# Patch embedding, selective state-space scan and two gated MLPs

A Trainium2 kernel in raw Bass, and a series of changes to it. Each change is traced through the code, then its result is given.

The kernel works on two halves of the batch, T = 320 tokens each, and `schedule()` lays out slots that pair one scan unit (8 channel tiles times 4 quarters, 32 units per half) with a few projection, norm or MLP steps; while the second half is scanned, the MLPs of the first half run as the paired steps. Per unit, Pool fills an `hs` slot in `input_term`, the scalar engine fills a `da` slot in `decay`, the vector engine runs `scan` and `times_c`, and the tensor engine broadcasts C into `cps`. Quarters of the first half are summed by identity matmuls into `work[NG - 1]`, those of the second half by vector adds into `acc`. MLP weights stream into `wraw` and are split into high and low parts in `ws` by the scalar engine and by Pool or the vector engine. Each engine walks the same slot list, some kinds of step one or two slots late, and counting semaphores order every buffer and PSUM bank.

## The inputs

The reference program's inputs, by name, type and shape:

~~~text
x: float32 [64, 750, 1]
L0_tok_W: float32 [512, 128]
L0_tok_b: float32 [512]
L0_attn_rms1_w: float32 [512]
L0_attn_in_proj_w: float32 [2688, 512]
L0_attn_dt_proj_w: float32 [1024, 128]
L0_attn_dt_proj_b: float32 [1024]
L0_attn_A_log: float32 [1024, 16]
L0_attn_D_skip: float32 [1024]
L0_attn_out_proj_w: float32 [512, 1024]
L0_attn_rms2_w: float32 [512]
L0_attn_gate_w: float32 [2048, 512]
L0_attn_up_w: float32 [2048, 512]
L0_attn_down_w: float32 [512, 2048]
L0_ffn_w_gate: float32 [2048, 512]
L0_ffn_w_up: float32 [2048, 512]
L0_ffn_w_down: float32 [512, 2048]
~~~

## The kernel

This version passes the check below.

~~~python
from contextlib import ExitStack
import concourse.bass as bass
from concourse import mybir
F32 = mybir.dt.float32
F32R = mybir.dt.float32r
ALU = mybir.AluOpType
ACT = mybir.ActivationFunctionType
P = 128
BATCH, SERIES = 64, 750
PATCH, HOP = 128, 64
STEPS = (SERIES // HOP) - 1
D = 512
DI = 1024
XB = 256
NS = 16
HID = 2048
EPS = 1e-5
NCH = 2
CB = BATCH // NCH
T = CB * STEPS
KD = D // P
KI = DI // P
HT = HID // P
NQ = 4
QU = NS // NQ
UNITS = KI * QU
BANK = 512
IN_DT, IN_X, IN_B, IN_CZ = 0, 1, 3, 5
IN_TILES = 5 + 2 * KI
IN_GROUPS = [(0, 5), (5, 9), (9, 13), (13, 17), (17, 21)]
S_TOKB, S_DTB, S_DSKIP, S_W1, S_W2 = 0, 4, 12, 20, 24
S_ALOG = 28
S_PICKX = S_ALOG + KI * NS
S_IDENT = S_PICKX + P
S_COLS = S_IDENT + P
NH, NB, ND, NC, NG = 4, 3, 2, 2, 4
HALVED = (1, 3)
WSLOT = 2 * D
DVE_SHARE = 6
NRAW, NW = 4, 3
HH = HT // 2
SPLITS = 4 * (HH + KD)
LOADS = KD + SPLITS
def a_steps(c):
    norm = [("tok", c), ("ln1_mean", c), ("ln1_var", c), ("rms1", c)]
    tiles = [[("dtp", c, m), ("xs", c, m), ("in_c", c, m), ("in_z", c, m)] for m in range(KI)]
    first = [("in_dt", c), ("in_b", c, 0), ("in_x", c, 0), ("in_b", c, 1), ("in_x", c, 1)]
    return norm, first, tiles
def m_steps(c):
    s = [("out", c, o) for o in range(KD)] + [("rms2", c)]
    for mlp in range(2):
        if mlp == 1:
            s += [("ln2_mean", c), ("ln2_var", c)]
        for half in range(2):
            s += [("gu", c, mlp, half, j) for j in range(HH)] + [("down", c, mlp, half, o) for o in range(KD)]
    return s
def schedule():
    norm0, first0, tiles0 = a_steps(0)
    norm1, first1, tiles1 = a_steps(1)
    dtp, xs, in_c, in_z = tiles0[0]
    slots = [(None, norm0 + first0[0:3] + [dtp, xs, in_c, in_z]), (None, first0[3:])]
    bg = [half for t in tiles0[1:] for half in (t[0::2], t[1::2])]
    bg += [norm1[0:2], norm1[2:3], norm1[3:4], first1]
    bg += [half for t in tiles1[:KI - 1] for half in (t[0::2], t[1::2])]
    assert len(bg) == UNITS
    slots += list(enumerate(bg))
    steps = m_steps(0)
    dtp, xs, in_c, in_z = tiles1[KI - 1]
    first = [[in_c, in_z] + steps[0:1], steps[1:2] + [dtp], steps[2:3], steps[3:4] + [xs], steps[4:5]]
    rest, left = steps[5:], UNITS - len(first)
    for u, bg in enumerate(first):
        slots.append((UNITS + u, bg))
    for u in range(left):
        slots.append((UNITS + len(first) + u, rest[len(rest) * u // left:len(rest) * (u + 1) // left]))
    slots.append((None, m_steps(1)))
    return slots
MIXFROM = 36
LATE = ("dtp", "xs", "in_c", "in_z", "out")
def late(slots, lag):
    def lag_of(i, s):
        return lag if i == 1 or (s[0] in LATE and slots[i][0] is not None) else 0
    return [(unit, [s for j in range(max(0, i - lag), i + 1) for s in slots[j][1] if lag_of(j, s) == i - j])
            for i, (unit, _) in enumerate(slots)]
def work_bank_uses():
    uses, counts, turn, banks = {}, [0] * NG, 0, NG - 1
    for unit, steps in schedule():
        if unit == UNITS:
            banks, turn = NG, NG - 1
        for s in steps:
            names = {"tok": [("tok", s[1], k) for k in range(KD)],
                     "gu": [(s, "gate"), (s, "up")]}.get(s[0], [s])
            for n in names:
                b = turn % banks
                uses[n] = (b, counts[b])
                counts[b] += 1
                turn += 1
    return uses
def build(nc, patches, tok_w, small, pick, w_in, w_dt, w_stream, out):
    slots = schedule()
    uses = work_bank_uses()
    silus = {s: i for i, s in enumerate(s for _, steps in slots for s in steps if s[0] in ("in_z", "gu"))}
    readers = [s for _, steps in slots for s in steps if s[0] in ("out", "gu", "down")]
    load_of = {s: i for i, s in enumerate(readers)}
    split_loads = [i for i, s in enumerate(readers) if s[0] != "out"]
    split_of = {readers[i]: k for k, i in enumerate(split_loads)}
    c_dram = nc.dram_tensor("c_rows", (NCH * KI, 2, P, T), F32, kind="Internal").ap()
    b_dram = nc.dram_tensor("b_rows", (NCH, XB, T), F32, kind="Internal").ap()
    with ExitStack() as ctx:
        def sb(name, shape, dtype=F32):
            return ctx.enter_context(nc.sbuf_tensor(name, shape, dtype))
        def sem(name):
            return ctx.enter_context(nc.semaphore(name))
        sm = sb("sm", [P, S_COLS])
        a_neg = sb("a_neg", [P, KI * NS])
        mean_w = sb("mean_w", [P, P])
        pick_c = sb("pick_c", [P, NQ * P], F32R)
        h = sb("h", [P, NCH, KD, T])
        a = sb("a", [P, NCH, KD, T])
        sq = sb("sq", [P, KD, T])
        xv = sq[:, 0:2, :]
        bs = sq[:, 2:4, :]
        rstd_ln = sb("rstd_ln", [P, T])
        rstd = sb("rstd", [P, T])
        dt = sb("dt", [P, KI, T])
        xf = sb("xf", [P, KI, T])
        z = sb("z", [P, KI, T])
        yg = sb("yg", [P, KI, T])
        c_part = sb("c_part", [P, 2, T], F32R)
        c_st = sb("c_st", [P, NC, 2, T], F32R)
        pair = sb("pair", [P, 2, T])
        sp_u, sp_l = pair[:, 0, :], pair[:, 1, :]
        gt = pair
        sp_e = sb("sp_e", [P, T])
        gs = sp_e
        th = sb("th", [P, 2, T])
        dtx = sb("dtx", [P, 2, T])
        bb = sb("bb", [P, NB, NQ * T])
        da = sb("da", [P, ND, NQ * T])
        hs = sb("hs", [P, NH, NQ, T])
        acc = sb("acc", [P, 2, T])
        ysum = sb("ysum", [P, T])
        eps_col = sb("eps_col", [P, 1])
        eps_ap = eps_col[:, :]
        with ExitStack() as prep:
            def sb_prep(name, shape):
                return prep.enter_context(nc.sbuf_tensor(name, shape, F32))
            pat = sb_prep("pat", [P, NCH, T])
            tokw = sb_prep("tokw", [P, D])
            win = sb_prep("win", [P, IN_TILES, D])
            wdt = sb_prep("wdt", [P, DI])
            hn = sb_prep("hn", [P, KD, T])
            dti = sb_prep("dti", [P, T])
            pick_in = sb_prep("pick_in", [P, NQ * P])
        wraw = sb("wraw", [P, NRAW, WSLOT])
        ws = sb("ws", [P, NW, 2, WSLOT], F32R)
        hn2 = sb("hn2", [P, 2, KD, T], F32R)
        gated = sb("gated", [P, 2, HH, T], F32R)
        work = [ctx.enter_context(nc.psum_tensor(f"work{i}", [P, BANK], F32)) for i in range(NG)]
        cps = [ctx.enter_context(nc.psum_tensor(f"c_bcast{i}", [P, 2, BANK], F32)) for i in range(2)]
        pat_loaded, tokw_loaded, small_loaded = sem("pat_loaded"), sem("tokw_loaded"), sem("small_loaded")
        win_loaded = [sem(f"win_loaded{g}") for g in range(len(IN_GROUPS))]
        wdt_loaded = sem("wdt_loaded")
        w_loaded = [sem(f"w_loaded{i}") for i in range(NRAW)]
        w_hi_done, w_lo_pool, w_lo_dve = sem("w_hi_done"), sem("w_lo_pool"), sem("w_lo_dve")
        c_hi_done, c_lo_done, c_stored = sem("c_hi_done"), sem("c_lo_done"), sem("c_stored")
        c_loaded = [sem(f"c_loaded{i}") for i in range(NC)]
        pick_loaded, pick_done = sem("pick_loaded"), sem("pick_done")
        hn2_hi, hn2_lo = sem("hn2_hi"), sem("hn2_lo")
        gated_raw, gated_hi, gated_lo = sem("gated_raw"), sem("gated_hi"), sem("gated_lo")
        bb_loaded = [sem(f"bb_loaded{i}") for i in range(NB)]
        b_stored = sem("b_stored")
        out_stored = sem("out_stored")
        consts_done = sem("consts_done")
        a_neg_exp = sem("a_neg_exp")
        a_neg_done = sem("a_neg_done")
        bank_full = [sem(f"bank_full{i}") for i in range(NG)]
        bank_free = [sem(f"bank_free{i}") for i in range(NG)]
        h_done = sem("h_done")
        centered = sem("centered")
        sq_done = sem("sq_done")
        ln_done = sem("ln_done")
        rstd_done = sem("rstd_done")
        norm_done = sem("norm_done")
        dti_done, xv_done, bs_done = sem("dti_done"), sem("xv_done"), sem("bs_done")
        sp_act = sem("sp_act")
        halved_done, h_summed, sum_done, sum_read = sem("halved_done"), sem("h_summed"), sem("sum_done"), sem("sum_read")
        sp_rest, sp_small = sem("sp_rest"), sem("sp_small")
        dt_ready, x_ready, z_ready = sem("dt_ready"), sem("x_ready"), sem("z_ready")
        th_done, th_used = sem("th_done"), sem("th_used")
        dtx_done, dbx_done, da_done, da_zeroed = sem("dtx_done"), sem("dbx_done"), sem("da_done"), sem("da_zeroed")
        scan_done, h_used, y_done = sem("scan_done"), sem("h_used"), sem("y_done")
        c_full, c_free = sem("c_full"), sem("c_free")
        res_done = sem("res_done")
        h1_done, final_done = sem("h1_done"), sem("final_done")
        dve_chain = sem("dve_chain")
        def bank(name):
            return work[uses[name][0]][:, 0:T]
        def full(eng, name):
            name = (name, "up") if name[0] == "gu" else name
            b, n = uses[name]
            eng.wait_ge(bank_full[b], n + 1)
        def free_of(name):
            return bank_free[uses[name][0]]
        def small_ap(col, i):
            return sm[:, col + i:col + i + 1]
        def norm_index(name, c):
            return [("ln1", 0), ("rms1", 0), ("ln1", 1), ("rms1", 1), ("rms2", 0), ("ln2", 0), ("rms2", 1),
                    ("ln2", 1)].index((name, c))
        def ln_index(name, c):
            return [("ln1", 0), ("ln1", 1), ("ln2", 0), ("ln2", 1)].index((name, c))
        def tile_of(s):
            return HH * (4 * s[1] + 2 * s[2] + s[3]) + s[4]
        def down_step(half, o):
            return ("down", half // 4, half // 2 % 2, half % 2, o)
        def mlp_norm(c, mlp):
            return 2 * c + mlp
        def on_dve(k):
            return k % DVE_SHARE == DVE_SHARE - 1
        def low_part(eng, k):
            n = len([i for i in range(k + 1) if on_dve(i) == on_dve(k)])
            eng.wait_ge(w_lo_dve if on_dve(k) else w_lo_pool, n)
        def splits_at(s):
            if s[0] == "out":
                return range(SPLITS * s[1], SPLITS * s[1] + NW - 1) if s[2] == KD - 1 else []
            if s in split_of and split_of[s] % SPLITS < SPLITS - NW + 1:
                return [split_of[s] + NW - 1]
            return []
        block = ctx.enter_context(nc.Block())
        @block.sync
        def _(sp):
            sp.dma_start(pat[:, :, :], patches).then_inc(pat_loaded, 16)
            sp.dma_start(tokw[:, :], tok_w).then_inc(tokw_loaded, 16)
            sp.dma_start(sm[:, :], small).then_inc(small_loaded, 16)
            sp.dma_start(pick_in[:, :], pick).then_inc(pick_loaded, 16)
            for g, (lo, hi) in enumerate(IN_GROUPS):
                sp.dma_start(win[:, lo:hi, :], w_in[:, lo:hi, :]).then_inc(win_loaded[g], 16)
                if g == 0:
                    sp.dma_start(wdt[:, :], w_dt).then_inc(wdt_loaded, 16)
            def load_b(u):
                c, m, q = u // UNITS, u % UNITS // QU, u % QU
                if u >= NB:
                    sp.wait_ge(dbx_done, u - NB + 1)
                if u % UNITS in (0, UNITS // 2):
                    sp.wait_ge(b_stored, 16 * (2 * c + 2 * m // KI + 1))
                rows = b_dram[c].rearrange("(g n) t -> g (n t)", n=NS)
                for g in range(2):
                    src = rows[2 * m + g:2 * m + g + 1, q * NQ * T:(q + 1) * NQ * T].to_broadcast([64, NQ * T])
                    sp.dma_start(bb[64 * g:64 * g + 64, u % NB, :], src).then_inc(bb_loaded[u % NB], 16)
            def load_c(t):
                sp.wait_ge(c_stored, 16 * (t + 1))
                if t >= NC:
                    sp.wait_ge(c_full, 2 * QU * (t - NC + 1))
                for odd in range(2):
                    for part in range(2):
                        src = c_dram[t, part].rearrange("(k o r) t -> o r k t", o=2, r=32)[odd]
                        lo = 64 * odd + 32 * part
                        sp.dma_start(c_st[lo:lo + 32, t % NC, :, :].bitcast(F32), src).then_inc(c_loaded[t % NC], 16)
            def load_w(i):
                if i >= len(readers):
                    return
                if i == 0:
                    full(sp, ("in_z", 1, 0))
                if i >= NRAW:
                    if readers[i - NRAW][0] == "out":
                        full(sp, readers[i - NRAW])
                    else:
                        low_part(sp, split_of[readers[i - NRAW]])
                sp.dma_start(wraw[:, i % NRAW, :], w_stream[i % LOADS]).then_inc(w_loaded[i % NRAW], 16)
            for unit, steps in late(slots, 1):
                if unit is not None and unit + NB - 1 < NCH * UNITS:
                    load_b(unit + NB - 1)
                for s in steps:
                    if s[0] == "in_b":
                        c, i = s[1:]
                        sp.wait_ge(bs_done, 2 * c + i + 1)
                        sp.dma_start(b_dram[c, i * P:(i + 1) * P, :], bs[:, i, :]).then_inc(b_stored, 16)
                        if c + i == 0:
                            for u in range(NB - 1):
                                load_b(u)
                    if s == ("in_c", 0, 0):
                        load_c(0)
                    if s == ("in_z", 1, 0):
                        for i in range(NRAW):
                            load_w(i)
                    if s in load_of and load_of[s] >= 1:
                        load_w(load_of[s] + NRAW - 1)
                if unit is not None and unit % QU == QU // 2 and unit // QU + 1 < NCH * KI:
                    load_c(unit // QU + 1)
            for c in range(NCH):
                for o in range(KD):
                    sp.wait_ge(final_done, KD * c + o + 1)
                    sp.dma_start(out[o * P:(o + 1) * P, c * T:(c + 1) * T], h[:, c, o, :]).then_inc(out_stored, 16)
            sp.wait_ge(out_stored, 16 * NCH * KD)
        @block.gpsimd
        def _(pool):
            nc.gpsimd.memset(da[:, :, :], 0.0).then_inc(da_zeroed, 1)
            def split_low(k):
                pool.wait_ge(w_hi_done, k + 1)
                nc.gpsimd.tensor_tensor(ws[:, k % NW, 1, :], wraw[:, split_loads[k] % NRAW, :],
                                        ws[:, k % NW, 0, :].bitcast(F32), ALU.subtract).then_inc(w_lo_pool, 1)
            def input_term(u):
                c, m, q = u // UNITS, u % UNITS // QU, u % QU
                t = c * KI + m
                if q == 0:
                    pool.wait_ge(dt_ready, t + 1)
                    pool.wait_ge(x_ready, t + 1)
                    if t >= 2:
                        pool.wait_ge(dbx_done, QU * (t - 1))
                    nc.gpsimd.tensor_tensor(dtx[:, t % 2, :], dt[:, m, :], xf[:, m, :], ALU.mult).then_inc(dtx_done, 1)
                    pool.wait_ge(dtx_done, t + 1)
                pool.wait_ge(bb_loaded[u % NB], 32 * (u // NB + 1))
                if u >= NH:
                    if u - NH < UNITS:
                        pool.wait_ge(h_summed, u - NH + 1)
                    else:
                        pool.wait_ge(h_used, u - NH - UNITS + 1)
                nc.gpsimd.tensor_tensor(hs[:, u % NH, :, :], dtx[:, t % 2, :].unsqueeze(1).to_broadcast([P, NQ, T]),
                                        bb[:, u % NB, :].rearrange("p (n t) -> p n t", t=T),
                                        ALU.mult).then_inc(dbx_done, 1)
            def softplus(c, m):
                i = KI * c + m
                pool.wait_ge(sp_rest, i + 1)
                nc.gpsimd.tensor_tensor(sp_u[:, :], sp_u[:, :], sp_l[:, :], ALU.add).then_inc(sp_small, 1)
                pool.wait_ge(sp_small, i + 1)
                nc.gpsimd.tensor_tensor(dt[:, m, :], dt[:, m, :], sp_u[:, :], ALU.add).then_inc(dt_ready, 1)
            for unit, steps in late(slots, 2):
                if unit is not None:
                    input_term(unit)
                for s in steps:
                    if s[0] == "dtp":
                        softplus(s[1], s[2])
                    for k in splits_at(s):
                        if not on_dve(k):
                            split_low(k)
        @block.scalar
        def _(act):
            tables = [""]
            def log_tables():
                if tables[0] != "log":
                    nc.scalar.preload_act_table_set("natural_log_exp_and_others")
                    tables[0] = "log"
            log_tables()
            act.wait_ge(small_loaded, 16)
            nc.scalar.activation(a_neg[:, :], sm[:, S_ALOG:S_ALOG + KI * NS], ACT.Exp).then_inc(a_neg_exp, 1)
            def decay(u):
                c, m, q = u // UNITS, u % UNITS // QU, u % QU
                if u == 0:
                    act.wait_ge(da_zeroed, 1)
                    act.wait_ge(a_neg_done, 1)
                act.wait_ge(dt_ready, c * KI + m + 1)
                if u >= ND:
                    act.wait_ge(scan_done, u - ND + 1)
                src = dt[:, m, :].rearrange("p (b t) -> p b t", t=STEPS)[:, :, 1:]
                for i in range(NQ):
                    dst = da[:, u % ND, i * T:(i + 1) * T].rearrange("p (b t) -> p b t", t=STEPS)[:, :, 1:]
                    n = m * NS + q * NQ + i
                    last = nc.scalar.activation(dst, src, ACT.Exp, scale=a_neg[:, n:n + 1])
                last.then_inc(da_done, 1)
            def split_high(k):
                i = split_loads[k]
                act.wait_ge(w_loaded[i % NRAW], 16 * (i // NRAW + 1))
                if k >= NW:
                    full(act, readers[split_loads[k - NW]])
                nc.scalar.copy(ws[:, k % NW, 0, :], wraw[:, i % NRAW, :]).then_inc(w_hi_done, 1)
            def hn2_high(c, mlp):
                n, v = mlp_norm(c, mlp), norm_index(("rms2", "ln2")[mlp], c)
                if n >= 1:
                    full(act, ("gu", (n - 1) // 2, (n - 1) % 2, 1, HH - 1))
                for k in range(KD):
                    act.wait_ge(norm_done, KD * v + k + 1)
                    nc.scalar.copy(hn2[:, 0, k, :], sq[:, k, :]).then_inc(hn2_hi, 1)
            def gated_high(n):
                act.wait_ge(gated_raw, n + 1)
                if n % HH == 0 and n >= HH:
                    full(act, down_step(n // HH - 1, KD - 1))
                nc.scalar.copy(gated[:, 0, n % HH, :], gt[:, n % 2, :]).then_inc(gated_hi, 1)
            def squares(x, v, written, count):
                log_tables()
                stored = {2: 2, 4: 4}.get(v, 0)
                if stored:
                    act.wait_ge(b_stored, 16 * stored)
                for k in range(KD):
                    act.wait_ge(written, KD * count + k + 1)
                    nc.scalar.activation(sq[:, k, :], x[:, k, :], ACT.Square).then_inc(sq_done, 1)
            def inverse_root(name, v):
                full(act, name)
                nc.scalar.activation(rstd_ln[:, :], bank(name), ACT.Ln, bias=eps_ap).then_inc(free_of(name), 1)
                act.wait_ge(free_of(name), uses[name][1] + 1)
                if v >= 1:
                    act.wait_ge(norm_done, KD * v)
                nc.scalar.activation(rstd[:, :], rstd_ln[:, :], ACT.Exp, scale=-0.5).then_inc(rstd_done, 1)
            def step(s):
                kind, c = s[0], s[1]
                if kind == "tok":
                    for k in range(KD):
                        full(act, ("tok", c, k))
                        nc.scalar.activation(h[:, c, k, :], bank(("tok", c, k)), ACT.Identity,
                                             bias=small_ap(S_TOKB, k)).then_inc(free_of(("tok", c, k)), 1)
                        act.wait_ge(free_of(("tok", c, k)), uses[("tok", c, k)][1] + 1)
                        act.sem_inc(h_done, 1)
                elif kind == "ln1_var":
                    squares(a[:, c, :, :], norm_index("ln1", c), centered, ln_index("ln1", c))
                    inverse_root(s, norm_index("ln1", c))
                elif kind == "rms1":
                    squares(a[:, c, :, :], norm_index("rms1", c), norm_done, norm_index("ln1", c))
                    inverse_root(s, norm_index("rms1", c))
                elif kind == "rms2":
                    squares(a[:, c, :, :], norm_index("rms2", c), res_done, c)
                    inverse_root(s, norm_index("rms2", c))
                    hn2_high(c, 0)
                elif kind == "ln2_var":
                    squares(a[:, c, :, :], norm_index("ln2", c), centered, ln_index("ln2", c))
                    inverse_root(s, norm_index("ln2", c))
                    hn2_high(c, 1)
                elif kind == "in_c":
                    t = KI * c + s[2]
                    if t >= 1:
                        act.wait_ge(c_stored, 16 * t)
                    full(act, s)
                    nc.scalar.copy(c_part[:, 0, :], bank(s)).then_inc(c_hi_done, 1)
                elif kind in ("in_dt", "in_x", "in_b", "xs"):
                    dst, done = {"in_dt": lambda: (dti[:, :], dti_done), "in_x": lambda: (xv[:, s[2], :], xv_done),
                                 "in_b": lambda: (bs[:, s[2], :], bs_done), "xs": lambda: (xf[:, s[2], :], x_ready)}[kind]()
                    if kind == "xs" and c >= 1:
                        act.wait_ge(y_done, KI * (c - 1) + s[2] + 1)
                    full(act, s)
                    nc.scalar.copy(dst, bank(s)).then_inc(done, 1)
                    act.wait_ge(done, {"in_dt": c + 1, "in_x": 2 * c + s[-1] + 1, "in_b": 2 * c + s[-1] + 1}.get(
                        kind, KI * c + s[-1] + 1))
                    act.sem_inc(free_of(s), 1)
                elif kind == "in_z":
                    silu(s, s)
                elif kind == "dtp":
                    m = s[2]
                    i = KI * c + m
                    if c >= 1:
                        act.wait_ge(y_done, KI * (c - 1) + m + 1)
                    log_tables()
                    if i >= 1:
                        act.wait_ge(dt_ready, i)
                    full(act, s)
                    nc.scalar.activation(dt[:, m, :], bank(s), ACT.Relu, bias=small_ap(S_DTB, m))
                    nc.scalar.activation(sp_u[:, :], bank(s), ACT.Abs, bias=small_ap(S_DTB, m)).then_inc(free_of(s), 1)
                    act.wait_ge(free_of(s), uses[s][1] + 1)
                    nc.scalar.activation(sp_u[:, :], sp_u[:, :], ACT.Exp, scale=-1.0).then_inc(sp_act, 1)
                    act.wait_ge(sp_act, 2 * i + 1)
                    nc.scalar.activation(sp_l[:, :], sp_u[:, :], ACT.Ln, bias=1.0).then_inc(sp_act, 1)
                elif kind == "gu":
                    silu(s, (s, "gate"))
                    n, j = tile_of(s), s[4]
                    if j >= 1:
                        gated_high(n - 1)
                    if j == HH - 1:
                        gated_high(n)
            def silu(s, name):
                i = silus[s]
                full(act, name)
                if i >= 2:
                    act.wait_ge(th_used, i - 1)
                tables[0] = "tanh"
                nc.scalar.activation(th[:, i % 2, :], bank(name), ACT.Tanh, scale=0.5).then_inc(th_done, 1)
            def store_c(t):
                act.wait_ge(c_lo_done, t + 1)
                act.dma_start(c_dram[t].rearrange("i p t -> p i t"), c_part[:, :, :].bitcast(F32)).then_inc(c_stored, 16)
            act_slots = late(slots, 1)
            for i, (unit, steps) in enumerate(act_slots):
                if unit == 0:
                    decay(0)
                if unit is not None and unit + 1 < NCH * UNITS:
                    decay(unit + 1)
                for s in act_slots[i - 1][1] if i else []:
                    if s[0] == "in_c":
                        store_c(KI * s[1] + s[2])
                for s in steps:
                    for k in splits_at(s):
                        split_high(k)
                    step(s)
        @block.vector
        def _(dve):
            chain = [0]
            def link(ins):
                chain[0] += 1
                ins.then_inc(dve_chain, 1)
                dve.wait_ge(dve_chain, chain[0])
            nc.vector.memset(eps_ap, EPS)
            nc.vector.memset(mean_w[:, :], 1.0 / D).then_inc(consts_done, 1)
            dve.wait_ge(pick_loaded, 16)
            nc.vector.tensor_copy(pick_c[:, :], pick_in[:, :]).then_inc(pick_done, 1)
            dve.wait_ge(a_neg_exp, 1)
            nc.vector.tensor_scalar(a_neg[:, :], a_neg[:, :], -1.0, None, ALU.mult).then_inc(a_neg_done, 1)
            def scan(u):
                flat = hs[:, u % NH, :, :].rearrange("p n t -> p (n t)")
                dve.wait_ge(dbx_done, u + 1)
                dve.wait_ge(da_done, u + 1)
                nc.vector.tensor_tensor_scan(flat, da[:, u % ND, :], flat, 0.0, ALU.mult, ALU.add).then_inc(scan_done, 1)
            def times_c(u):
                dve.wait_ge(scan_done, u + 1)
                for half in range(2):
                    pair = hs[:, u % NH, 2 * half:2 * half + 2, :]
                    dve.wait_ge(c_full, 2 * u + half + 1)
                    nc.vector.tensor_tensor(pair, pair, cps[half][:, :, 0:T], ALU.mult).then_inc(c_free, 1)
            def add_states(u):
                c, m, q = u // UNITS, u % UNITS // QU, u % QU
                slot = hs[:, u % NH, :, :]
                dve.wait_ge(c_free, 2 * u + 2)
                if c == 0:
                    if q in HALVED:
                        nc.vector.tensor_tensor(slot[:, 0:2, :], slot[:, 0:2, :], slot[:, 2:4, :],
                                                ALU.add).then_inc(halved_done, 1)
                elif q == 0:
                    nc.vector.tensor_tensor(acc[:, :, :], slot[:, 0:2, :], slot[:, 2:4, :], ALU.add).then_inc(h_used, 1)
                else:
                    link(nc.vector.tensor_tensor(acc[:, :, :], acc[:, :, :], slot[:, 0:2, :], ALU.add))
                    nc.vector.tensor_tensor(acc[:, :, :], acc[:, :, :], slot[:, 2:4, :], ALU.add).then_inc(h_used, 1)
                if c == 1:
                    dve.wait_ge(h_used, u - UNITS + 1)
                    if q == QU - 1:
                        link(nc.vector.tensor_tensor(ysum[:, :], acc[:, 0, :], acc[:, 1, :], ALU.add))
                        if m == KI - 1:
                            gate_y(c, m, ysum[:, :])
            def gate_y(c, m, total):
                t = KI * c + m
                dve.wait_ge(x_ready, t + 1)
                if c == 0:
                    dve.wait_ge(sum_done, t + 1)
                nc.vector.scalar_tensor_tensor(out=ysum[:, :], in0=xf[:, m, :], scalar=small_ap(S_DSKIP, m),
                                               in1=total, op0=ALU.mult, op1=ALU.add).then_inc(sum_read, 1)
                dve.wait_ge(sum_read, t + 1)
                dve.wait_ge(z_ready, t + 1)
                if c >= 1:
                    full(dve, ("out", c - 1, KD - 1))
                nc.vector.scalar_tensor_tensor(out=yg[:, m, :], in0=ysum[:, :], scalar=0.5, in1=z[:, m, :],
                                               op0=ALU.mult, op1=ALU.mult).then_inc(y_done, 1)
            def center(name, src, dst, done):
                full(dve, name)
                for k in range(KD):
                    nc.vector.tensor_tensor(dst[:, k, :], src[:, k, :], bank(name), ALU.subtract).then_inc(centered, 1)
                dve.wait_ge(centered, KD * done)
                dve.sem_inc(free_of(name), 1)
            def silu2(s, name, dst, done):
                i = silus[s]
                dve.wait_ge(th_done, i + 1)
                return nc.vector.scalar_tensor_tensor(out=dst, in0=th[:, i % 2, :], scalar=1.0, in1=bank(name),
                                                      op0=ALU.add, op1=ALU.mult)
            def step(s):
                kind, c = s[0], s[1]
                if kind == "ln1_mean":
                    center(s, h[:, c, :, :], a[:, c, :, :], ln_index("ln1", c) + 1)
                elif kind == "ln2_mean":
                    dve.wait_ge(h1_done, KD * (c + 1))
                    center(s, h[:, c, :, :], a[:, c, :, :], ln_index("ln2", c) + 1)
                elif kind in ("ln1_var", "ln2_var"):
                    name = kind[0:3]
                    dst = a[:, c, :, :] if name == "ln1" else sq[:, :, :]
                    dve.wait_ge(rstd_done, norm_index(name, c) + 1)
                    for k in range(KD):
                        nc.vector.tensor_tensor(dst[:, k, :], a[:, c, k, :], rstd[:, :], ALU.mult).then_inc(norm_done, 1)
                    if name == "ln2":
                        hn2_low(c, 1)
                elif kind in ("rms1", "rms2"):
                    dve.wait_ge(rstd_done, norm_index(kind, c) + 1)
                    if (kind, c) == ("rms1", 1):
                        full(dve, ("in_z", 0, KI - 1))
                    dst, w = (hn, S_W1) if kind == "rms1" else (sq, S_W2)
                    for k in range(KD):
                        nc.vector.scalar_tensor_tensor(out=dst[:, k, :], in0=a[:, c, k, :], scalar=small_ap(w, k),
                                                       in1=rstd[:, :], op0=ALU.mult, op1=ALU.mult).then_inc(norm_done, 1)
                    if kind == "rms2":
                        hn2_low(c, 0)
                elif kind == "in_c":
                    t = KI * c + s[2]
                    dve.wait_ge(c_hi_done, t + 1)
                    nc.vector.tensor_tensor(c_part[:, 1, :], bank(s), c_part[:, 0, :].bitcast(F32),
                                            ALU.subtract).then_inc(c_lo_done, 1)
                    dve.wait_ge(c_lo_done, t + 1)
                    dve.sem_inc(free_of(s), 1)
                elif kind == "in_z":
                    if c >= 1:
                        dve.wait_ge(y_done, KI * (c - 1) + s[2] + 1)
                    silu2(s, s, z[:, s[2], :], None).then_inc(z_ready, 1)
                    dve.wait_ge(z_ready, KI * c + s[2] + 1)
                    dve.sem_inc(free_of(s), 1)
                    dve.sem_inc(th_used, 1)
                elif kind == "dtp":
                    i = KI * c + s[2]
                    dve.wait_ge(sp_act, 2 * i + 2)
                    link(nc.vector.tensor_scalar(sp_e[:, :], sp_u[:, :], 1.0, -1.0, ALU.add, ALU.add))
                    nc.vector.tensor_tensor(sp_u[:, :], sp_u[:, :], sp_e[:, :], ALU.subtract).then_inc(sp_rest, 1)
                elif kind == "out":
                    full(dve, s)
                    nc.vector.tensor_tensor(a[:, c, s[2], :], a[:, c, s[2], :], bank(s), ALU.add).then_inc(res_done, 1)
                    dve.wait_ge(res_done, KD * c + s[2] + 1)
                    dve.sem_inc(free_of(s), 1)
                elif kind == "gu":
                    n, j = tile_of(s), s[4]
                    if n == 0:
                        dve.wait_ge(dt_ready, NCH * KI)
                    link(silu2(s, (s, "gate"), gs[:, :], None))
                    dve.sem_inc(free_of((s, "gate")), 1)
                    dve.sem_inc(th_used, 1)
                    full(dve, s)
                    if n >= 2:
                        dve.wait_ge(gated_lo, n - 1)
                    nc.vector.scalar_tensor_tensor(out=gt[:, n % 2, :], in0=gs[:, :], scalar=0.5, in1=bank((s, "up")),
                                                   op0=ALU.mult, op1=ALU.mult).then_inc(gated_raw, 1)
                    if j >= 1:
                        gated_low(n - 1)
                    dve.wait_ge(gated_raw, n + 1)
                    dve.sem_inc(free_of((s, "up")), 1)
                    if j == HH - 1:
                        gated_low(n)
                elif kind == "down":
                    mlp, half, o = s[2], s[3], s[4]
                    full(dve, s)
                    into = a if mlp == 0 else h
                    ins = nc.vector.tensor_tensor(into[:, c, o, :], into[:, c, o, :], bank(s), ALU.add)
                    if (mlp, half) == (1, 1):
                        ins.then_inc(final_done, 1)
                        dve.wait_ge(final_done, KD * c + o + 1)
                    else:
                        link(ins)
                    dve.sem_inc(free_of(s), 1)
                    if (mlp, half) == (0, 1):
                        nc.vector.tensor_tensor(h[:, c, o, :], h[:, c, o, :], a[:, c, o, :], ALU.add).then_inc(h1_done, 1)
            def split_low(k):
                dve.wait_ge(w_hi_done, k + 1)
                nc.vector.tensor_tensor(ws[:, k % NW, 1, :], wraw[:, split_loads[k] % NRAW, :],
                                        ws[:, k % NW, 0, :].bitcast(F32), ALU.subtract).then_inc(w_lo_dve, 1)
            def gated_low(n):
                dve.wait_ge(gated_hi, n + 1)
                nc.vector.tensor_tensor(gated[:, 1, n % HH, :], gt[:, n % 2, :], gated[:, 0, n % HH, :].bitcast(F32),
                                        ALU.subtract).then_inc(gated_lo, 1)
            def hn2_low(c, mlp):
                n = mlp_norm(c, mlp)
                for k in range(KD):
                    dve.wait_ge(hn2_hi, KD * n + k + 1)
                    nc.vector.tensor_tensor(hn2[:, 1, k, :], sq[:, k, :], hn2[:, 0, k, :].bitcast(F32),
                                            ALU.subtract).then_inc(hn2_lo, 1)
            for unit, steps in late(slots, 1):
                pieces = []
                if unit is not None:
                    pieces = [lambda u=unit: scan(u), lambda u=unit: times_c(u), lambda u=unit: add_states(u)]
                    if unit % QU == 0 and 0 < unit <= UNITS:
                        pieces.append(lambda m=unit // QU - 1: gate_y(0, m, work[NG - 1][:, 0:T]))
                    if unit % QU == 0 and unit > UNITS:
                        pieces.insert(2, lambda m=unit // QU - KI - 1: gate_y(1, m, ysum[:, :]))
                todo = []
                for s in steps:
                    todo.append(lambda s=s: step(s))
                    todo += [lambda k=k: split_low(k) for k in splits_at(s) if on_dve(k)]
                mix = pieces + todo
                if unit is not None and unit >= MIXFROM:
                    mix = sum(([p] + todo[i:i + 1] for i, p in enumerate(pieces)), []) + todo[len(pieces):]
                for f in mix:
                    f()
        @block.tensor
        def _(pe):
            def product(name, pairs):
                b, n = uses[name]
                if n >= 1:
                    pe.wait_ge(bank_free[b], n)
                elif b == NG - 1:
                    pe.wait_ge(sum_read, KI)
                for k, (w, x, *ready) in enumerate(pairs):
                    if ready:
                        pe.wait_ge(*ready)
                    last = nc.tensor.matmul(work[b][:, 0:T], w, x, start=(k == 0), stop=(k == len(pairs) - 1))
                last.then_inc(bank_full[b], 1)
            def c_broadcast(u):
                c, m, q = u // UNITS, u % UNITS // QU, u % QU
                t = KI * c + m
                if u == 0:
                    pe.wait_ge(pick_done, 1)
                pe.wait_ge(c_loaded[t % NC], 64 * (t // NC + 1))
                for half in range(2):
                    if u >= 1:
                        pe.wait_ge(c_free, 2 * (u - 1) + half + 1)
                    for i in range(2):
                        lo = (2 * half + i) * P
                        rows = slice(64 * (q % 2), 64 * (q % 2) + 64)
                        last = nc.tensor.matmul(cps[half][:, i, 0:T], pick_c[rows, lo:lo + P],
                                                c_st[rows, t % NC, q // 2, :], start=True, stop=True)
                    last.then_inc(c_full, 1)
            def state_sum(u):
                m, q = u // QU, u % QU
                if q == 0 and m >= 1:
                    pe.wait_ge(sum_read, m)
                if q in HALVED:
                    pe.wait_ge(halved_done, len(HALVED) * m + HALVED.index(q) + 1)
                else:
                    pe.wait_ge(c_free, 2 * u + 2)
                states = NQ // 2 if q in HALVED else NQ
                for i in range(states):
                    last = nc.tensor.matmul(work[NG - 1][:, 0:T], sm[:, S_IDENT:S_IDENT + P], hs[:, u % NH, i, :],
                                            start=(q == 0 and i == 0), stop=(q == QU - 1 and i == states - 1))
                    if i < states - 1:
                        continue
                    last.then_inc(h_summed, 1)
                if q == QU - 1:
                    pe.wait_ge(h_summed, u + 1)
                    pe.sem_inc(sum_done, 1)
            def split_products(w, x, *ready):
                return [(w[i], x[j], *ready) for i, j in ((0, 0), (0, 1), (1, 0))]
            def split_weights(s, i):
                return [ws[:, split_of[s] % NW, part, i * P:(i + 1) * P] for part in range(2)]
            def step(s):
                kind, c = s[0], s[1]
                if kind == "tok":
                    if c == 0:
                        pe.wait_ge(pat_loaded, 16)
                        pe.wait_ge(tokw_loaded, 16)
                    for k in range(KD):
                        product(("tok", c, k), [(tokw[:, k * P:(k + 1) * P], pat[:, c, :])])
                elif kind in ("ln1_mean", "ln2_mean"):
                    if kind == "ln1_mean":
                        pe.wait_ge(consts_done, 1)
                    written = h_done if kind == "ln1_mean" else h1_done
                    product(s, [(mean_w[:, :], h[:, c, k, :], written, KD * c + k + 1) for k in range(KD)])
                elif kind in ("ln1_var", "ln2_var", "rms1", "rms2"):
                    v = norm_index(kind[0:3] if kind[0] == "l" else kind, c)
                    product(s, [(mean_w[:, :], sq[:, k, :], sq_done, KD * v + k + 1) for k in range(KD)])
                elif kind in ("in_dt", "in_x", "in_b", "in_c", "in_z"):
                    t = {"in_dt": IN_DT, "in_x": IN_X + s[-1], "in_b": IN_B + s[-1], "in_c": IN_CZ + 2 * s[-1],
                         "in_z": IN_CZ + 2 * s[-1] + 1}[kind]
                    v = norm_index("rms1", c)
                    if c == 0:
                        for g, (lo, hi) in enumerate(IN_GROUPS):
                            if lo == t:
                                pe.wait_ge(win_loaded[g], 16)
                    product(s, [(win[:, t, k * P:(k + 1) * P], hn[:, k, :], norm_done, KD * v + k + 1) for k in range(KD)])
                elif kind == "dtp":
                    if c == 0 and s[2] == 0:
                        pe.wait_ge(wdt_loaded, 16)
                    pe.wait_ge(dti_done, c + 1)
                    product(s, [(wdt[:, s[2] * P:(s[2] + 1) * P], dti[:, :])])
                elif kind == "xs":
                    m = s[2]
                    if c == 0 and m == 0:
                        pe.wait_ge(small_loaded, 16)
                    pe.wait_ge(xv_done, 2 * c + m // 4 + 1)
                    rows = slice(32 * (m % 4), 32 * (m % 4) + 32)
                    product(s, [(sm[rows, S_PICKX:S_PICKX + P], xv[rows, m // 4, :])])
                elif kind == "out":
                    i = load_of[s]
                    pe.wait_ge(w_loaded[i % NRAW], 16 * (i // NRAW + 1))
                    product(s, [(wraw[:, i % NRAW, m * P:(m + 1) * P], yg[:, m, :], y_done, KI * c + m + 1)
                                for m in range(KI)])
                elif kind == "gu":
                    n = mlp_norm(c, s[2])
                    low_part(pe, split_of[s])
                    for i, part in enumerate(("gate", "up")):
                        product((s, part), [p for k in range(KD) for p in
                                            split_products(
                                                split_weights(s, KD * i + k), [hn2[:, j, k, :] for j in range(2)],
                                                hn2_lo, KD * n + k + 1)])
                elif kind == "down":
                    done = HH * (4 * c + 2 * s[2] + s[3])
                    low_part(pe, split_of[s])
                    product(s, [p for k in range(HH) for p in
                                split_products(split_weights(s, k), [gated[:, j, k, :] for j in range(2)], gated_lo, done + k + 1)])
            for unit, steps in slots:
                if unit is not None:
                    c_broadcast(unit)
                    if 0 < unit <= UNITS:
                        state_sum(unit - 1)
                for s in steps:
                    step(s)
def kernel(**inputs):
    import numpy as np
    import concourse.bacc as bacc
    from concourse.bass_utils import run_bass_kernel_spmd
    g = {k: np.asarray(v) for k, v in inputs.items()}
    f = np.float32
    def cols(v, n):
        return v.reshape(n, P).T
    x = g["x"][:, :, 0]
    starts = [i * HOP for i in range(STEPS)]
    assert starts[-1] + PATCH <= SERIES < starts[-1] + HOP + PATCH
    pat = np.stack([x[:, s:s + PATCH] for s in starts], 1).reshape(BATCH * STEPS, PATCH).T
    pat = pat.reshape(P, NCH, T)
    wi = g["L0_attn_in_proj_w"]
    z0, x0, b0, c0, d0 = 0, DI, DI + XB, DI + 2 * XB, 2 * DI + 2 * XB
    starts = [d0, x0, x0 + P, b0, b0 + P]
    for m in range(KI):
        starts += [c0 + m * P, z0 + m * P]
    by_state = np.arange(P).reshape(P // NS, NS).T.ravel()
    order = {s: (s + by_state if c0 <= s < c0 + DI else s + np.arange(P)) for s in starts}
    w_in = np.stack([wi[order[s]].T.reshape(KD, P, P).transpose(1, 0, 2).reshape(P, D) for s in starts], 1)
    row, ch = np.arange(P)[:, None] % 32, np.arange(P)[None, :]
    pick_x = (row == 16 * (ch // 64) + ch % 16).astype(f)
    pick_c = np.concatenate([row == (P // NS) * i + ch // 16 for i in range(NQ)], 1).astype(f)
    small = np.concatenate([
        cols(g["L0_tok_b"], KD), cols(g["L0_attn_dt_proj_b"], KI), cols(g["L0_attn_D_skip"], KI),
        cols(g["L0_attn_rms1_w"], KD), cols(g["L0_attn_rms2_w"], KD),
        g["L0_attn_A_log"].reshape(KI, P, NS).transpose(1, 0, 2).reshape(P, KI * NS), pick_x, np.eye(P, dtype=f)], 1)
    def mlp(gate, up, down):
        gt = gate.T.reshape(KD, P, HT, P).transpose(2, 1, 0, 3).reshape(HT, P, D)
        ut = up.T.reshape(KD, P, HT, P).transpose(2, 1, 0, 3).reshape(HT, P, D)
        gu = np.concatenate([gt, ut], 2)
        dn = down.reshape(KD, P, 2, HH, P).transpose(2, 0, 4, 3, 1).reshape(2, KD, P, WSLOT)
        return [gu[:HH], dn[0], gu[HH:], dn[1]]
    wo = g["L0_attn_out_proj_w"].reshape(KD, P, KI, P).transpose(0, 3, 2, 1).reshape(KD, P, WSLOT)
    w_stream = np.concatenate([wo] + mlp(g["L0_attn_gate_w"], g["L0_attn_up_w"], g["L0_attn_down_w"])
                           + mlp(g["L0_ffn_w_gate"], g["L0_ffn_w_up"], g["L0_ffn_w_down"]), 0)
    arrays = {
        "patches": pat, "tok_w": g["L0_tok_W"].T, "small": small, "pick": pick_c, "w_in": w_in, "w_dt": g["L0_attn_dt_proj_w"].T,
        "w_stream": w_stream}
    arrays = {k: np.ascontiguousarray(v) for k, v in arrays.items()}
    nc = bacc.Bacc("TRN2", target_bir_lowering=False, num_devices=1)
    aps = [nc.dram_tensor(k, v.shape, mybir.dt.from_np(v.dtype), kind="ExternalInput").ap() for k, v in arrays.items()]
    out = nc.dram_tensor("out", (D, BATCH * STEPS), F32, kind="ExternalOutput").ap()
    build(nc, *aps, out)
    r = run_bass_kernel_spmd(nc, [arrays], core_ids=[0])
    return np.ascontiguousarray(r.results[0]["out"].T).reshape(BATCH, STEPS, D)
~~~

## The check

Each version is built for the chip and then run in the instruction-level simulator with its race detector on. The run must end, and the outputs must be finite and agree with the reference within bounds. A version can fail by a data race (a PSUM bank conflict among them), a semaphore race, a deadlock, NaN or inf, wrong values, a read of memory that it has not written, or a refusal by the build. The simulator fills memory that was never written with NaN and refuses most reads of bytes that still belong to an earlier tile.

## Change 1, to the kernel above

~~~diff
--- before.py
+++ after.py
@@ -324,14 +324,17 @@
                 pool.wait_ge(sp_small, i + 1)
                 nc.gpsimd.tensor_tensor(dt[:, m, :], dt[:, m, :], sp_u[:, :], ALU.add).then_inc(dt_ready, 1)
             for unit, steps in late(slots, 2):
-                if unit is not None:
-                    input_term(unit)
-                for s in steps:
+                first = 1 if unit is not None and unit > UNITS + 4 else 0
+                for i, s in enumerate(steps):
+                    if i == first and unit is not None:
+                        input_term(unit)
                     if s[0] == "dtp":
                         softplus(s[1], s[2])
                     for k in splits_at(s):
                         if not on_dve(k):
                             split_low(k)
+                if unit is not None and len(steps) <= first:
+                    input_term(unit)
         @block.scalar
         def _(act):
             tables = [""]
@@ -472,9 +475,9 @@
                     if s[0] == "in_c":
                         store_c(KI * s[1] + s[2])
                 for s in steps:
+                    step(s)
                     for k in splits_at(s):
                         split_high(k)
-                    step(s)
         @block.vector
         def _(dve):
             chain = [0]
~~~

On the scalar engine, split_high now follows step(s), and on Pool, input_term moves behind the first step's work in units above UNITS + 4. Two things are to be checked: whether the w_hi_done count that split_low awaits ahead of input_term can arrive without any scan that input_term feeds, and whether input_term runs exactly once per unit for every length of steps.

`rest` spreads 50 steps over 27 units, so unit 41 gets `rest[7:9]`: gate/up tile 7 (j = 7) and the first down step. `splits_at` gives that tile k = 7 + 2 = 9, and 9 % 6 is 3, so Pool splits it. With `first` = 1, Pool issues `split_low(9)` ahead of `input_term(41)`, and it waits for w_hi_done of 10.

The tenth increment is `split_high(9)`, now behind `step(s)`. At `j == HH - 1` that step ends in `gated_high(n)`, which waits for gated_raw of 8, the vector engine's write of `gt` for tile 7. From MIXFROM on the vector engine runs scan(41) before that step, and scan(41) waits for dbx_done of 42, raised by `input_term(41)`. That call stands behind `split_low(9)`, so the circle is closed. Units 38 to 40 escape: their first tiles are 1, 3 and 5, and `gated_high(n - 1)` asks for a tile of the slot before.

`i == first` fires at index 0 or 1, and `len(steps) <= first` covers shorter lists, so input_term is placed once per unit. The engines stall in slot 41.

Verdict: it deadlocks.

Result: the version deadlocked.

~~~text
DeadlockException: Deadlock detected!
simulate(): machine quiescent with 19 timeline(s) still parked — deadlock:
  Core 0: PL waits for ACT, ACT waits for DVE, DVE waits for PL.
  Core 0: PL is stuck at I-835 (TensorTensor, kernel.py:299): w_hi_done (Sem113) is 9 and must be >= 10. ACT I-1894 (TensorCopy, kernel.py:367) would add 1, but comes 2 instructions after I-1891, where ACT is stuck; 86 more instructions would add to it.
  Core 0: ACT is stuck at I-1891 (TensorCopy, kernel.py:379): gated_raw (Sem125) is 7 and must be >= 8. DVE I-3495 (TensorScalarPtr, kernel.py:607) w
~~~

## Change 2, to the kernel above

~~~diff
--- before.py
+++ after.py
@@ -34,7 +34,8 @@
 S_IDENT = S_PICKX + P
 S_COLS = S_IDENT + P
 NH, NB, ND, NC, NG = 4, 3, 2, 2, 4
-HALVED = (1, 3)
+HALVED = (0, 3)
+HALVED_POOL = 1
 WSLOT = 2 * D
 DVE_SHARE = 6
 NRAW, NW = 4, 3
@@ -183,6 +184,7 @@
         norm_done = sem("norm_done")
         dti_done, xv_done, bs_done = sem("dti_done"), sem("xv_done"), sem("bs_done")
         sp_act = sem("sp_act")
+        halved_pool = sem("halved_pool")
         halved_done, h_summed, sum_done, sum_read = sem("halved_done"), sem("h_summed"), sem("sum_done"), sem("sum_read")
         sp_rest, sp_small = sem("sp_rest"), sem("sp_small")
         dt_ready, x_ready, z_ready = sem("dt_ready"), sem("x_ready"), sem("z_ready")
@@ -323,9 +325,16 @@
                 nc.gpsimd.tensor_tensor(sp_u[:, :], sp_u[:, :], sp_l[:, :], ALU.add).then_inc(sp_small, 1)
                 pool.wait_ge(sp_small, i + 1)
                 nc.gpsimd.tensor_tensor(dt[:, m, :], dt[:, m, :], sp_u[:, :], ALU.add).then_inc(dt_ready, 1)
+            def halve(u):
+                slot = hs[:, u % NH, :, :]
+                pool.wait_ge(c_free, 2 * u + 2)
+                nc.gpsimd.tensor_tensor(slot[:, 0:2, :], slot[:, 0:2, :], slot[:, 2:4, :],
+                                        ALU.add).then_inc(halved_pool, 1)
             for unit, steps in late(slots, 2):
                 if unit is not None:
                     input_term(unit)
+                    if unit < UNITS and unit % QU == HALVED_POOL + 1:
+                        halve(unit - 1)
                 for s in steps:
                     if s[0] == "dtp":
                         softplus(s[1], s[2])
@@ -761,10 +770,13 @@
             for unit, steps in slots:
                 if unit is not None:
                     c_broadcast(unit)
-                    if 0 < unit <= UNITS:
+                    pooled = (unit - 1) % QU == HALVED_POOL
+                    if 0 < unit <= UNITS and not pooled:
                         state_sum(unit - 1)
                 for s in steps:
                     step(s)
+                if unit is not None and 0 < unit <= UNITS and pooled:
+                    state_sum(unit - 1)
 def kernel(**inputs):
     import numpy as np
     import concourse.bacc as bacc
~~~

HALVED becomes (0, 3), and Pool gains a halve function that folds hs for quarter 1, whose state_sum moves behind the steps of its slot. Two things are to be checked: whether state_sum for that quarter reads hs only after halve's write and counts each state once, and whether the hs slot that halve touches is not rewritten by input_term before it is summed.

For unit 1, Pool calls `halve(1)` in its slot for unit 2. It waits for c_free of 4, overwrites states 0 and 1 of hs slot 1 with folded sums and raises halved_pool. On the tensor engine state_sum(1) has q = 1, which is outside HALVED = (0, 3), so it takes `pe.wait_ge(c_free, 2 * u + 2)`, also 4. The second product of times_c(1) raises c_free to 4 and releases both. The dtp and in_c steps now ahead of the call wait on dti_done, win_loaded, norm_done and bank_free, counts that halve does not raise. The first identity matmul therefore reads state 0 of slot 1 with no order against Pool's write: a data race.

A second fault sits beside it. `states = NQ // 2 if q in HALVED else NQ` leaves four states, so a folded slot would count states 2 and 3 twice. The unordered read is met first, at the first of those four matmuls, before any output exists.

Reuse of the slot is ordered behind the sum: input_term(5) waits for h_summed of 2, raised by the last matmul of state_sum(1).

Verdict: it fails with a data race.

Result: the version failed with a data race.

~~~text
RaceCondition: Single-core race (core 0)
READ(hs) without proper synchronization with prior op WRITE(hs) which is Pool instruction #13, but this READ is only synchronized with Pool instructions through #11.
Prior Instruction I-597 :  PL TensorTensor wait:S[c_free]>=4 out=[dt.float32@hs_set+1280:[[5120, 128], [1, 640]]] in=[dt.float32@hs_set+1280:[[5120, 128], [1, 640]], dt.float32@hs_set+1920:[[5120, 128], [1, 640]]] op=AluOpType.add  update:S[halved_pool]++1
Current Instruction I-4932 :  PE Matmult wait:S[c_free]>=4 out=[dt.float32@work3_set:[[512, 128], [1, 320]]] in=[dt.float32@hs_set+1280:[[5120, 128], [1, 320]], dt.float32@sm_set+284:[[412, 128], [1, 128]]] start_tensor_calc=False stop_tensor_calc=False tile_size=(128, 128) tile_position=(0, 0) 
~~~

## Change 3, to the kernel above

~~~diff
--- before.py
+++ after.py
@@ -650,7 +650,7 @@
                     todo += [lambda k=k: split_low(k) for k in splits_at(s) if on_dve(k)]
                 mix = pieces + todo
                 if unit is not None and unit >= MIXFROM:
-                    mix = sum(([p] + todo[i:i + 1] for i, p in enumerate(pieces)), []) + todo[len(pieces):]
+                    mix = sum((todo[i:i + 1] + [p] for i, p in enumerate(pieces)), []) + todo[len(pieces):]
                 for f in mix:
                     f()
         @block.tensor
~~~

From unit MIXFROM on, the vector engine runs one entry of todo ahead of each entry of pieces instead of after it. Two things are to be checked: whether the first step of a slot can get its bank_full, th_done and gated_hi counts before scan(unit) has run, and whether gate_y(1, m) still finds ysum complete and unmodified at its new place in the order.

From unit 36 the vector engine runs the first step, `scan(unit)`, the next entry, `times_c(unit)`, and so on. At unit 36 the first step is out 3, whose product the tensor engine issues in slot 35. For a later slot u the product follows c_broadcast(u), which waits for c_free up to 2u, so for times_c(u - 1). Pool's weight splits stand behind input_term(u), which waits for h_used of u - 35, so add_states(u - 4). The scalar engine's decay(u + 1) waits for scan_done of u, so scan(u - 1); its tanh then needs bank_full and an older th_used, and `gated_high` needs gated_raw from this step or the tile before. bank_full, th_done and gated_hi all arrive without scan(u).

`gate_y(1, m)` for m below KI - 1 runs where unit % QU is 0 and remains behind times_c and ahead of add_states(unit). The preceding unit has q = 3, and its `link` waits until ysum is written. The steps and splits in between write a, h, sq, hn2, gs, gt, gated and ws. The next sum into ysum comes in add_states(unit + 3), so gate_y finds it complete.

Verdict: it passes the check.

Result: the version passed the check.

## Change 4, to the kernel above

~~~diff
--- before.py
+++ after.py
@@ -466,7 +466,7 @@
             for i, (unit, steps) in enumerate(act_slots):
                 if unit == 0:
                     decay(0)
-                if unit is not None and unit + 1 < NCH * UNITS:
+                if unit is not None and unit + 1 < NCH * UNITS and unit < UNITS + 5:
                     decay(unit + 1)
                 for s in act_slots[i - 1][1] if i else []:
                     if s[0] == "in_c":
@@ -475,6 +475,8 @@
                     for k in splits_at(s):
                         split_high(k)
                     step(s)
+                    if s is steps[0] and unit is not None and unit + 1 < NCH * UNITS and unit >= UNITS + 5:
+                        decay(unit + 1)
         @block.vector
         def _(dve):
             chain = [0]
~~~

From unit UNITS + 5 on, the scalar engine calls decay(unit + 1) after the first step of the slot rather than at its head. Two things are to be checked: whether every such slot has a first step, so that decay runs once for each unit, and whether that first step can finish without waiting on work behind the scan that decay(unit + 1) feeds.

In these slots `late(slots, 1)` moves only the kinds in LATE, so gu, down and ln2 steps stay in their slots. The boundaries 50 * u // 27 advance by 1 or 2, so each of units 37 to 63 has a first step. Head calls at units 0 to 36, with decay(0), cover units 0 to 37. The new call at units 37 to 62 covers 38 to 63. Each unit gets one decay in order, and `dve.wait_ge(da_done, u + 1)` still counts the unit being scanned.

The heaviest first steps look no further than their own slot. In slot 41, gate/up tile 7 ends in gated_high(7), waiting for the vector step of slot 41. That step stands behind scan(41), fed by decay(41) in slot 40, and ahead of scan(42), which decay(42) feeds. In slot 51, `hn2_high` waits for norm_done from ln2_var, behind scan(51) and ahead of scan(52). The products they need follow c_broadcast of the same unit, which waits for times_c one unit back. decay(u + 1) then waits for scan_done of u, so scan(u - 1), which has released that da slot.

Verdict: it passes the check.

Result: the version passed the check.

## Change 5, to the kernel above

~~~diff
--- before.py
+++ after.py
@@ -71,7 +71,7 @@
     for u, bg in enumerate(first):
         slots.append((UNITS + u, bg))
     for u in range(left):
-        slots.append((UNITS + len(first) + u, rest[len(rest) * u // left:len(rest) * (u + 1) // left]))
+        slots.append((UNITS + len(first) + u, rest[-(-len(rest) * u // left):-(-len(rest) * (u + 1) // left)]))
     slots.append((None, m_steps(1)))
     return slots
 MIXFROM = 36
~~~

The boundaries that divide rest among units 37 to 63 are rounded up instead of down. Two things are to be checked: whether the new slices place each step of rest in exactly one slot and in the same order, and whether the waits between engines stay free of a cycle when steps share a slot with different scan, times_c and input_term units.

`-(-len(rest) * u // left)` is the ceiling of 50u / 27: 0, 2, 4, 6, 8, 10, 12, 13 and on to 50. Each slice ends where the next begins, so all 50 steps appear once and in order, one or two per slot. `uses`, `silus` and `load_of` number steps by that order, and the bank switch at unit 32 lies before rest, so no count changes.

Slot heads still look back: input_term(u) waits for add_states(u - 4), c_broadcast(u) for times_c(u - 1), decay(u + 1) for scan(u - 1). Slot 37 now holds tiles 0 and 1. Pool issues input_term(37), then splits 0 to 3; split_low(3) needs split_high(3), which waits for tile 0's product, and that needs split_low(0), earlier on Pool. Slot 40 holds tiles 6 and 7. The scalar engine issues `split_high(9)` before tile 7's step, so Pool passes split_low(9) and reaches input_term(41) while gated_high(7) waits for the vector step of slot 40. That step needs scan(40) and times_c(40), whose inputs stand at slot heads. No wait points at a later slot, and those inside a slot close no circle in the order traced above, so no cycle forms.

Verdict: it passes the check.

Result: the version passed the check.

## Change 6, to the kernel above

~~~diff
--- before.py
+++ after.py
@@ -34,7 +34,8 @@
 S_IDENT = S_PICKX + P
 S_COLS = S_IDENT + P
 NH, NB, ND, NC, NG = 4, 3, 2, 2, 4
-HALVED = (1, 3)
+HALVED = (0, 3)
+HALVED_POOL = 1
 WSLOT = 2 * D
 DVE_SHARE = 6
 NRAW, NW = 4, 3
@@ -183,6 +184,7 @@
         norm_done = sem("norm_done")
         dti_done, xv_done, bs_done = sem("dti_done"), sem("xv_done"), sem("bs_done")
         sp_act = sem("sp_act")
+        halved_pool = sem("halved_pool")
         halved_done, h_summed, sum_done, sum_read = sem("halved_done"), sem("h_summed"), sem("sum_done"), sem("sum_read")
         sp_rest, sp_small = sem("sp_rest"), sem("sp_small")
         dt_ready, x_ready, z_ready = sem("dt_ready"), sem("x_ready"), sem("z_ready")
@@ -323,9 +325,16 @@
                 nc.gpsimd.tensor_tensor(sp_u[:, :], sp_u[:, :], sp_l[:, :], ALU.add).then_inc(sp_small, 1)
                 pool.wait_ge(sp_small, i + 1)
                 nc.gpsimd.tensor_tensor(dt[:, m, :], dt[:, m, :], sp_u[:, :], ALU.add).then_inc(dt_ready, 1)
+            def halve(u):
+                slot = hs[:, u % NH, :, :]
+                pool.wait_ge(c_free, 2 * u + 2)
+                nc.gpsimd.tensor_tensor(slot[:, 0:2, :], slot[:, 0:2, :], slot[:, 2:4, :],
+                                        ALU.add).then_inc(halved_pool, 1)
             for unit, steps in late(slots, 2):
                 if unit is not None:
                     input_term(unit)
+                    if unit < UNITS and unit % QU == HALVED_POOL + 1:
+                        halve(unit - 1)
                 for s in steps:
                     if s[0] == "dtp":
                         softplus(s[1], s[2])
@@ -687,9 +696,11 @@
                     pe.wait_ge(sum_read, m)
                 if q in HALVED:
                     pe.wait_ge(halved_done, len(HALVED) * m + HALVED.index(q) + 1)
+                elif q == HALVED_POOL:
+                    pe.wait_ge(halved_pool, m + 1)
                 else:
                     pe.wait_ge(c_free, 2 * u + 2)
-                states = NQ // 2 if q in HALVED else NQ
+                states = NQ // 2 if q in HALVED or q == HALVED_POOL else NQ
                 for i in range(states):
                     last = nc.tensor.matmul(work[NG - 1][:, 0:T], sm[:, S_IDENT:S_IDENT + P], hs[:, u % NH, i, :],
                                             start=(q == 0 and i == 0), stop=(q == QU - 1 and i == states - 1))
@@ -761,10 +772,13 @@
             for unit, steps in slots:
                 if unit is not None:
                     c_broadcast(unit)
-                    if 0 < unit <= UNITS:
+                    pooled = (unit - 1) % QU == HALVED_POOL
+                    if 0 < unit <= UNITS and not pooled:
                         state_sum(unit - 1)
                 for s in steps:
                     step(s)
+                if unit is not None and 0 < unit <= UNITS and pooled:
+                    state_sum(unit - 1)
 def kernel(**inputs):
     import numpy as np
     import concourse.bacc as bacc
~~~

Pool takes over halving hs for quarter 1 through halve and halved_pool, HALVED becomes (0, 3), and that quarter's state_sum follows the slot's steps. Two things are to be checked: whether halve is ordered after times_c and before both state_sum and the input_term that reuses the hs slot, and whether the accumulation in work[NG - 1] stays intact while the slot's steps run first.

Pool calls halve at units 2, 6, ..., 30 for u = 1, 5, ..., 29. It waits for c_free of 2u + 2, so both products of times_c(u) are done. add_states leaves q = 1 alone, since HALVED is (0, 3). state_sum(u) waits for halved_pool of m + 1, the count after tile m's fold, and takes two states, which hold 0 + 2 and 1 + 3. input_term(u + 4) waits for h_summed of u + 1, raised by the last of those matmuls, so the slot is rewritten only after the sum.

Before unit 32 `banks` is NG - 1 = 3, so the steps of these slots write work 0 to 2. The page "PSUM — Partial Sum Buffer" of the Trainium skill says an opening matmul clears the bits of its own bank only, so the sum in work 3 keeps its state. The quarters still run in order: 0 at a head, 1 at the tail of the next slot, 2 and 3 at later heads, with `start` only at q = 0. The steps put first cannot await this sum: h_summed of u + 1 is needed by input_term(u + 4), three slots on.

Verdict: it passes the check.

Result: the version passed the check.

## Change 7, to the kernel above

~~~diff
--- before.py
+++ after.py
@@ -759,11 +759,13 @@
                     product(s, [p for k in range(HH) for p in
                                 split_products(split_weights(s, k), [gated[:, j, k, :] for j in range(2)], gated_lo, done + k + 1)])
             for unit, steps in slots:
-                if unit is not None:
+                if unit is not None and unit <= UNITS + 4:
                     c_broadcast(unit)
                     if 0 < unit <= UNITS:
                         state_sum(unit - 1)
-                for s in steps:
+                for j, s in enumerate(steps):
+                    if j == len(steps) - 1 and unit is not None and UNITS + 4 <= unit < 2 * UNITS - 1:
+                        c_broadcast(unit + 1)
                     step(s)
 def kernel(**inputs):
     import numpy as np
~~~

For units above UNITS + 4, the tensor engine issues c_broadcast before the last step of the preceding slot instead of at the unit's own head. Two things are to be checked: whether each unit is broadcast exactly once with its c_st slot loaded, and whether the c_free wait in c_broadcast(unit + 1) can be met before that last step is issued, for every length of steps.

Head calls cover units 0 to 36, and the new call at units 36 to 62 covers 37 to 63. Each of those slots has a last step, so every unit is broadcast once. `pe.wait_ge(c_loaded[t % NC], 64 * (t // NC + 1))` stays inside, and load_c runs ahead: tile 10, used from unit 40, is requested at unit 38 and waits for c_full of 72, reached with unit 35.

Unit 37 holds `rest[0:1]`, the single gate/up tile 0, so its last step is its first. The tensor engine issues c_broadcast(38) before that tile's product, waiting for c_free of 2 * 37 + 1 = 75. Units 0 to 36 supply 74; the next comes from times_c(37). From MIXFROM on the vector engine runs scan(37), the tile's step, then times_c(37). The step's `silu2` waits for th_done, the scalar engine's tanh waits for bank_full of the gate product, and that product stands behind c_broadcast(38). The circle is closed.

Two-step slots escape, since the first product precedes the call. Slot 36 escapes because out 3, its first vector step, was multiplied in slot 35. Slot 37 stalls.

Verdict: it deadlocks.

Result: the version deadlocked.

~~~text
DeadlockException: Deadlock detected!
simulate(): machine quiescent with 16 timeline(s) still parked — deadlock:
  Core 0: DVE waits for ACT, ACT waits for PE, PE waits for DVE.
  Core 0: DVE is stuck at I-3349 (TensorScalarPtr, kernel.py:543): th_done (Sem163) is 16 and must be >= 17. ACT I-1812 (Activation, kernel.py:461) would add 1, but comes 2 instructions after I-1811, where ACT is stuck; 63 more instructions would add to it.
  Core 0: ACT is stuck at I-1811 (EventSemaphore, just before kernel.py:461): bank_full0 (Sem136) is 30 and must be >= 31. PE I-5828 (Matmult, kernel.py:667) would add 1, but comes 16 instructions after I-5798, where PE is stuck; 42 more instructions would add to it.
  Core 0: PE is stuck at I-5798 (Matmult,
~~~

## Change 8, to the kernel above

~~~diff
--- before.py
+++ after.py
@@ -81,6 +81,14 @@
         return lag if i == 1 or (s[0] in LATE and slots[i][0] is not None) else 0
     return [(unit, [s for j in range(max(0, i - lag), i + 1) for s in slots[j][1] if lag_of(j, s) == i - j])
             for i, (unit, _) in enumerate(slots)]
+def hold_back(slots):
+    out, held = [], []
+    for unit, steps in slots:
+        steps, held = held + steps, []
+        if unit is not None and unit >= UNITS + 5 and steps and steps[-1][0] in ("gu", "down"):
+            steps, held = steps[:-1], steps[-1:]
+        out.append((unit, steps))
+    return out
 def work_bank_uses():
     uses, counts, turn, banks = {}, [0] * NG, 0, NG - 1
     for unit, steps in schedule():
@@ -636,7 +644,7 @@
                     dve.wait_ge(hn2_hi, KD * n + k + 1)
                     nc.vector.tensor_tensor(hn2[:, 1, k, :], sq[:, k, :], hn2[:, 0, k, :].bitcast(F32),
                                             ALU.subtract).then_inc(hn2_lo, 1)
-            for unit, steps in late(slots, 1):
+            for unit, steps in hold_back(late(slots, 1)):
                 pieces = []
                 if unit is not None:
                     pieces = [lambda u=unit: scan(u), lambda u=unit: times_c(u), lambda u=unit: add_states(u)]
~~~

A new hold_back function makes the vector engine run a slot's last gu or down step at the start of the next slot's steps, from UNITS + 5 on. Two things are to be checked: whether other engines awaiting gated_raw, bank_free or th_used from a held step can proceed while scan(unit + 1) runs first, and whether every step and its split_low run once, in order, through the final slot.

A step held from slot u runs right after scan(u + 1). That scan needs da_done from decay(u + 1), at the head of the scalar engine's slot u, and dbx_done from input_term(u + 1), behind Pool's splits of slot u. Those splits need `split_high(k)`, which stands ahead of `step(s)`. Take unit 47, whose last step is tile 15 (j = 7, k = 21). The scalar engine waits in gated_high(15) for gated_raw of 16, with split_high(21) and decay(48) already issued. Pool passes split_low(21) and input_term(48), scan(48) runs, and the held step follows. Products of slot 48 may wait for its gated_lo or bank_free, but from the tensor engine times_c(48) needs only c_broadcast(48), issued at the slot's head. th_used is asked for two tiles back, run by then.

`held + steps` keeps the order. Slot 50 ends in ln2_mean, outside ("gu", "down"), so nothing is held there. Slot 63 holds the last down step; the final slot has unit None, puts it before m_steps(1) and holds nothing. todo is built from these lists, so each `split_low` travels with its step.

Verdict: it passes the check.

Result: the version passed the check.
